# A change to a kernel

A Trainium2 kernel in raw Bass. Each change is traced through the code before it is run; then its result is given, and at the end why.

## The inputs

From the reference program:

~~~python
kernel_name = 'mk_decoder_preln_d2_seqx_r8_4de48b'
~~~

The reference program's inputs, by name, type and shape:

~~~text
x: float32 [64, 64, 256]
ctx_512: float32 [64, 64, 64]
L0_attn_norm_scale: float32 [256]
L0_attn_in_proj_w: float32 [256, 1284]
L0_attn_conv_weight: float32 [4, 512]
L0_attn_conv_bias: float32 [512]
L0_attn_A_log: float32 [4]
L0_attn_dt_bias: float32 [4]
L0_attn_D: float32 [512]
L0_attn_out_proj_w: float32 [512, 256]
L0_xattn_Wq: float32 [2048, 256]
L0_xattn_w_kc_q: float32 [16, 128, 192]
L0_xattn_w_kc_kv: float32 [16, 128, 64]
L0_xattn_W_qr: float32 [16, 192, 64]
L0_xattn_W_kr: float32 [16, 64, 64]
L0_xattn_Wo: float32 [256, 2048]
L0_ffn_Wr: float32 [256, 7]
L0_ffn_br: float32 [7]
L0_ffn_gate_bias: float32 [7]
L0_ffn_Wup: float32 [7, 256, 256]
L0_ffn_bup: float32 [7, 256]
L0_ffn_Wgate: float32 [7, 256, 256]
L0_ffn_bgate: float32 [7, 256]
L0_ffn_Wdown: float32 [7, 256, 256]
L0_ffn_bdown: float32 [7, 256]
L0_ffn_Wsu: float32 [256, 256]
L0_ffn_bsu: float32 [256]
L0_ffn_Wsg: float32 [256, 256]
L0_ffn_bsg: float32 [256]
L0_ffn_Wsd: float32 [256, 256]
L0_ffn_bsd: float32 [256]
L1_attn_time_decay: float32 [256]
L1_attn_time_first: float32 [256]
L1_attn_time_mix_key: float32 [1, 1, 256]
L1_attn_time_mix_value: float32 [1, 1, 256]
L1_attn_time_mix_receptance: float32 [1, 1, 256]
L1_attn_Wk: float32 [256, 256]
L1_attn_Wv: float32 [256, 256]
L1_attn_Wr: float32 [256, 256]
L1_attn_Wo: float32 [256, 256]
L1_ffn_gate_w: float32 [64, 256]
L1_ffn_mask_up_w: float32 [8, 256, 8]
L1_ffn_gate_proj_w: float32 [8, 176, 256]
L1_ffn_up_proj_w: float32 [8, 176, 256]
L1_ffn_down_proj_w: float32 [8, 256, 176]
L1_ffn_inv_map: int32 [8, 8]
~~~

## The kernel

This version passes the check below. Parts that the changes do not touch are left out, as marked.

~~~python
from contextlib import ExitStack
import numpy as np
import concourse.bass as bass
from concourse import mybir
# ... lines 5 to 10 stand in the diff
NT = 32
TB = 2
# ... lines 13 to 18 stand in the diff
NH = 16
NEG = -1.0e38
class Call:
    def __init__(self, select, args, kwargs):
# ... lines 23 to 28 stand in the diff
    n = 1
    for d in ap.shape[1:]:
        n *= d
    return n
def pointers(args):
    return sum(not isinstance(a, (int, float)) and a is not None and len(a.shape) == 2 and a.shape[1] == 1
               for a in args)
class Lengths:
    def matmul(self, out, lhsT, rhs, **_):
        return 4 * width(rhs) / 2.4
    def transpose(self, out, in_, ident):
        return 108
    def activation(self, out, in_, func, bias=0.0, **_):
        return 70 + width(out) / 1.2 + 93 * pointers([bias])
# ... lines 43 to 60 left out
    tensor_tensor_scan = scan
class PoolLengths(Lengths):
    def tensor_tensor(self, out, in0, in1, how):
        return 150 + width(out) * (2.1 if how != ALU.pow else 250)
    def tensor_scalar(self, out, *_):
# ... lines 66 to 71 stand in the diff
LAG = {"pe": 197, "act": 150, "dve": 128, "pool": 80, "sp": 2500}
class Ins:
    def __init__(self, queue, call, after, lane, job):
        self.queue, self.call, self.after, self.lane, self.job = queue, call, after, lane, job
        self.sem, self.step, self.value, self.end, self.used = None, 1, 0, None, False
class Queue:
    def __init__(self, name, sem, lengths):
        self.name, self.sem, self.lengths = name, sem, lengths
        self.lanes, self.pending, self.lane, self.job = {}, {}, -1, 0
        self.order = []
    def wait(self, *tokens):
        self.pending.setdefault(self.lane, []).extend(x for x in tokens if x is not None)
    def put(self, call, *tokens):
        self.wait(*tokens)
        ins = Ins(self, call, self.pending.pop(self.lane, []), self.lane, self.job)
        ins.sem = self.sem
        self.lanes.setdefault(self.lane, []).append(ins)
        return ins
    def dma(self, call, sem, *tokens):
        ins = self.put(call, *tokens)
        ins.sem, ins.step, ins.used = sem, 16, True
        return ins
    @property
    def last(self):
        lane = self.lanes.get(self.lane)
        return lane[-1] if lane else None
    def play(self, eng):
        seen = {}
        for ins in self.order:
            for dep in ins.after:
                if seen.get(id(dep.sem), 0) < dep.value:
                    seen[id(dep.sem)] = dep.value
                    eng.wait_ge(dep.sem, dep.value)
            done = ins.call.on(eng)
            if ins.used:
                done.then_inc(ins.sem, ins.step)
def order(queues):
    clock = {q: 0.0 for q in queues}
    heads = {(q, lane): 0 for q in queues for lane in q.lanes}
    ready = {}
    counts = {}
    table = [0]
    def other(ins):
        t = TABLES.get(ins.call.args[2], 0) if ins.queue.name == "act" else 0
        return t if t != table[0] else 0
    left = sum(len(v) for q in queues for v in q.lanes.values())
    while left:
        best = None
        for (q, lane), n in heads.items():
            ins = q.lanes[lane][n] if n < len(q.lanes[lane]) else None
            if ins is None:
                continue
            at = ready.get(ins)
            if at is None:
                at = 0.0
                for dep in ins.after:
# ... lines 128 to 134 stand in the diff
            key = (max(at, clock[q]) + (SWITCH_NS if other(ins) else 0), ins.job)
            if best is None or key < best[0]:
                best = (key, q, lane, ins)
        assert best is not None, "the lanes wait for each other"
        (start, _), q, lane, ins = best
        heads[(q, lane)] += 1
        length = ins.call.on(q.lengths)
        if other(ins):
# ... lines 143 to 145 left out
        ins.end = clock[q]
        q.order.append(ins)
        left -= 1
    for q in queues:
        for ins in q.order:
            for dep in ins.after:
                dep.used = True
    for q in queues:
        for ins in q.order:
            if ins.used:
# ... lines 156 to 162 stand in the diff
}
def build(nc, t, out):
    ctx = ExitStack()
    with ctx:
        def sb(name, n, parts=P, dt=F32):
            return ctx.enter_context(nc.sbuf_tensor(name, [parts, n], dt))
        sems = {}
        def sem(name):
            if name not in sems:
                sems[name] = ctx.enter_context(nc.semaphore(name))
            return sems[name]
        SB = {n: sb("c_" + n, w) for n, w in {**CONSTS, **PARAMS}.items()}
        X = sb("X", NT * 256)[:, :].rearrange("p (t c) -> p t c", t=NT)
        Aw = sb("Aw", 2 * 1024)[:, :].rearrange("p (k n) -> p k n", k=2)
        Bw = sb("Bw", 8 * 256)[:, :].rearrange("p (h n) -> p h n", h=8)
        BIG = sb("BIG", 12448)
# ... lines 179 to 186 stand in the diff
        banks = [ctx.enter_context(nc.psum_tensor(f"ps{i}", [P, 512], F32)) for i in range(8)]
        def program():
            T = Queue("pe", sem("s_pe"), Lengths())
            V = Queue("dve", sem("s_dve"), Lengths())
            A = Queue("act", sem("s_act"), Lengths())
            G = Queue("pool", sem("s_pool"), PoolLengths())
            S = Queue("sp", sem("s_sp"), Lengths())
            queues = (T, V, A, G, S)
            ident = SB["ident"][:, :]
            loads = {}
            def load(name, dst, src, wait=()):
                s = sem("l_" + name)
                S.wait(*wait)
# ... lines 200 to 203 left out
            def load_x(n):
                xsem.append(S.dma(op(lambda e: e.dma_start, X[:, 4 * n:4 * n + 4, :],
                    t["x"][512 * n:512 * n + 512, :].rearrange("(t p) c -> p t c", p=P)),
                      sem(f"l_x{n}")))
            load_x(0)
            for name in ("convw", "convb", "dskip", "alog", "dtb", "tri", "gt", "w_out"):
                load(name, SB[name][:, :], t[name])
# ... lines 211 to 217 stand in the diff
            moe_b = BIG[:, 12288:12320].rearrange("p (a e k) -> p a e k", a=2, e=8)
            moe_r = BIG[:, 12320:12334].rearrange("p (k n) -> p k n", k=2)
            WG = BIG[:, 0:5632].rearrange("p (k n) -> p k n", k=2)
            WD = BIG[:, 5632:8448].rearrange("p (k n) -> p k n", k=11)
            MG = BIG[0:64, 8448:11264]
            MW = BIG[:, 11264:11392].rearrange("p (k n) -> p k n", k=2)
            GW = BIG[:, 11392:11520].rearrange("p (k n) -> p k n", k=2)
            PM = BIG[0:64, 11520:11584]
# ... lines 226 to 229 left out
            mix = SB["mix"][:, :].rearrange("p (m k) -> p m k", m=3)
            omx = om[:, :].rearrange("p (m k) -> p m k", m=3)
            td65v = td65[:, :].rearrange("p (k b s) -> p k b s", k=2, b=NB)
            tdf = SB["tdf"]
            def mm(out_ap, lhsT, rhs, start, stop):
                return op(lambda e: e.matmul, out_ap, lhsT, rhs, start=start, stop=stop, skip_group_check=True)
            half = V.put(op(lambda e: e.memset, mhalf[:, :], -0.5))
            win_ok = []
            V.wait(loads["w_in"], loads["nscale"])
            for k in range(2):
                win_ok.append(V.put(op(lambda e: e.tensor_scalar, w_in[:, k, :], w_in[:, k, :],
                    SB["nscale"][:, k:k + 1], None, ALU.mult)))
            win_ok = win_ok[-1]
            ea = A.put(op(lambda e: e.activation, acst[:, 0:4], SB["alog"][:, :], ACT.Exp), loads["alog"])
            a_ok = V.put(op(lambda e: e.tensor_scalar, acst[:, 4:8], acst[:, 0:4], -1.0, None, ALU.mult), ea)
            jobs = [0]
            class Thread:
                def __init__(self, i):
                    self.i, self.done, self.at = i, [], 0
# ... lines 249 to 254 stand in the diff
                    T.wait(self.free[b])
                    return b, banks[b]
                def start(self, blk=None, rank=0):
                    jobs[0] += 1
                    for q in queues:
                        q.lane, q.job = self.i, jobs[0]
                    self.ao = self.so = 0
                    for q in (V, G, S):
                        q.wait(*self.done)
                    if blk is not None:
                        for q in (V, G):
                            q.wait(*xdone.get(blk, ()))
                def cut(self, n, parts=P):
                    self.ao += n
                    assert self.ao <= ARENA, self.ao
                    return arenas[self.i][0:parts, self.ao - n:self.ao]
                def sm(self, n):
                    self.so += n
                    assert self.so <= SMALL, self.so
                    return stores[self.i][:, self.so - n:self.so]
                def end(self, blk=None):
                    self.done = [q.last for q in (T, V, A, G)]
                    if blk is not None:
                        xdone[blk] = list(self.done)
                    for q in queues:
                        q.lane, q.job = -1, 0
            xdone = {}
            threads = [Thread(i) for i in range(NTH)]
            def norm(th, blk, hview, rms=None):
                st = th.sm(12).rearrange("p (t c) -> p t c", t=TB)
                mv = th.sm(4).rearrange("p (t c) -> p t c", t=TB)
                w = th.sm(16).rearrange("p (a t) -> p a t", t=TB)
                V.wait(xsem[blk * TB // 4])
# ... lines 288 to 298 left out
                V.wait(g)
# ... lines 300 to 308 left out
            def turned(th, h, ready, dst):
                b, ps = th.bank()
                T.wait(loads["ident"])
                for k in range(2):
                    for i in range(TB):
                        tok = T.put(op(lambda e: e.transpose, ps[:, k * 256 + i * P:k * 256 + i * P + P],
                    h[:, i, k * P:k * P + P], ident), ready)
                th.free[b] = c = A.put(op(lambda e: e.activation, dst, ps[:, :].rearrange("p (k n) -> p k n", k=2)
                    if len(dst.shape) == 3 else
                    ps[:, :].rearrange("p (k b s) -> p k b s", k=2, b=NB),
                    ACT.Copy), tok)
                return c
            def stage1(th, blk):
                th.start(blk)
                t0 = blk * TB
                hl = th.cut(512).rearrange("p (t c) -> p t c", t=TB)
                h = th.cut(512).rearrange("p (t c) -> p t c", t=TB)
                hT = th.cut(512).rearrange("p (k n) -> p k n", k=2)
# ... lines 327 to 329 left out
                hn = norm(th, blk, lambda i, x: [(hl[:, i, :], x)], lambda i: h[:, i, :])
                xa = G.put(op(lambda e: e.tensor_tensor, X[:, t0:t0 + TB, :], X[:, t0:t0 + TB, :], hl[:, :, :], ALU.add), hn)
                ht = turned(th, h, hn, hT[:, :, :])
                dz = th.sm(64).rearrange("p (a c) -> p a c", a=8)
                b, ps = th.bank()
                T.wait(ht, win_ok)
# ... lines 336 to 344 left out
                v2 = V.put(op(lambda e: e.tensor_scalar, dz[:, 4, :], dz[:, 0, :], 0.0, None, ALU.max))
# ... lines 346 to 352 left out
                V.wait(loads["convw"], loads["convb"])
                for g in range(2):
# ... lines 355 to 360 left out
                    for f in range(2):
                        ff = 2 * g + f
                        src = ps[:, f * 256:f * 256 + 256]
# ... lines 364 to 389 left out
                T.wait(loads["tri"])
                for i in range(TB):
# ... lines 392 to 394 left out
                    E = cv[:, 2 * i:2 * i + 2, :].rearrange("p a (b n) -> p (a b) n", b=2)
# ... lines 396 to 399 left out
                    A.wait(xa)
                    th.free[b] = xt_ok = A.put(op(lambda e: e.activation,
                    xt[:, :, :], ps[:, :].rearrange("p (f n) -> p f n", f=4), ACT.Copy), tok)
                    G.wait(dt_ok, loads["gt"], bc_mm)
                    for f in range(4):
                        gh = G.put(op(lambda e: e.tensor_scalar, Gh[:, f, :], SB["gt"][:, :],
                                      dz[:, 6, 4 * i + f:4 * i + f + 1], 1.0, ALU.mult, ALU.mult))
                    b, ps2 = th.bank()
                    cb = T.put(mm(ps2[:, 0:P], BC[:, 0, ts], BC[:, 1, ts], True, True), bc_ok)
                    th.free[b] = cm = V.put(op(lambda e: e.tensor_tensor, cbm, ps2[:, 0:P], SB["tri"][:, :], ALU.mult),
                                            cb, loads["tri"])
# ... lines 411 to 422 left out
                    V.wait(loads["dskip"])
# ... lines 424 to 434 left out
            def products(th, hf):
# ... lines 436 to 446 left out
                for name, dst, src in (("wqr", wqr, t["wqr"][:, hs, :]), ("wkr", wkr, t["wkr"][:, hs, :]),
                                       ("wkcq", wkcq, t["wkcq"][:, :, hs, :]), ("wq", wq, t["wq"][:, hs, :]),
                                       ("wkc", wkc, t["wkc"][:, hs, :]), ("wo", wo, t["wo"][:, hs, :])):
                    L[name] = S.dma(op(lambda e: e.dma_start, dst, src), sem(f"l_{name}{hf}"))
# ... lines 451 to 496 left out
            def stage2(th, blk):
                th.start(blk)
                t0 = blk * TB
# ... lines 500 to 507 left out
                hT = pt_[:, 512:1024].rearrange("p (k n) -> p k n", k=2)
# ... lines 509 to 511 left out
                hn = norm(th, blk, lambda i, x: [(h[:, i, :], x)])
                cosb = SB["cos"][:, :].unsqueeze(1).broadcast_to([P, NB, 64])
                r1 = G.put(op(lambda e: e.tensor_tensor, R1[:, :, :], CT[:, :, :], cosb, ALU.mult), ct, loads["cos"], loads["sin"])
# ... lines 515 to 522 left out
                ht = turned(th, h, hn, hT[:, :, :])
# ... lines 524 to 528 left out
                T.wait(*pre_done)
# ... lines 530 to 539 left out
                for i in range(TB):
                    mxs = th.sm(16)
                    sms = th.sm(16)
                    for g in range(2):
# ... lines 544 to 549 left out
                        dst = Pm[:, 4 * g:4 * g + 4, :].rearrange("p h (e l) -> p (h e) l", e=2)
                        V.wait(pv_read)
# ... lines 552 to 555 left out
                    dst, dst, sms[:, 8 * g:8 * g + 8].unsqueeze(2).broadcast_to([P, 8, 64]), ALU.mult), v)
# ... lines 557 to 559 left out
                        A.wait(pv_read)
# ... lines 561 to 572 left out
                    th.free[b] = V.put(op(lambda e: e.tensor_tensor, X[:, t0 + i, :], ps[:, 0:256], X[:, t0 + i, :],
                    ALU.add), tok)
                th.end(blk)
            def load_moe():
                w = ()
                load("moe_r", moe_r, t["moe_r"], w)
                load("moe_b", moe_b, t["moe_b"], w)
                load("bdn", bdn[:, :], t["bdn"], w)
# ... lines 581 to 596 stand in the diff
                        tok = T.put(mm(ps[:, 8 * i:8 * i + 7], hT[:, k, i * P:i * P + P], moe_r[:, k, :],
                                       k == 0, k == 1), ht, loads["moe_r"])
                r = lambda n: th.sm(TB * n).rearrange("p (t n) -> p t n", t=TB)
                gl, W, W2, t8, ms, t2, gm, pr, mx, sm = (r(7), r(13), r(13), r(8), r(7), r(7), r(7), r(8), r(1), r(1))
                z = G.put(op(lambda e: e.memset, W[:, :, 7:13], 3.0e38))
                z = G.put(op(lambda e: e.memset, pr[:, :, 7:8], 1.0))
                bc = lambda n: SB[n][:, :].unsqueeze(1).broadcast_to([P, TB, 7])
                th.free[b] = v = V.put(op(lambda e: e.tensor_tensor,
                    gl[:, :, :], ps[:, 0:16].rearrange("p (t n) -> p t n", t=TB)[:, :, 0:7], bc("rb"), ALU.add),
                    tok, loads["rb"], loads["gb"])
                v = V.put(op(lambda e: e.tensor_tensor, W[:, :, 0:7], gl[:, :, :], bc("gb"), ALU.add), v, z)
                for i in range(TB):
# ... lines 609 to 614 stand in the diff
                v = V.put(op(lambda e: e.tensor_reduce, mx[:, :, 0], gm[:, :, :], AX, ALU.max), v)
                v = V.put(op(lambda e: e.tensor_tensor, gm[:, :, :], gm[:, :, :], mx[:, :, :].broadcast_to([P, TB, 7]),
                    ALU.subtract), v)
                a = A.put(op(lambda e: e.activation, gm[:, :, :], gm[:, :, :], ACT.Exp), v)
                v = V.put(op(lambda e: e.tensor_reduce, sm[:, :, 0], gm[:, :, :], AX, ALU.add), a)
# ... lines 620 to 688 stand in the diff
                t0 = blk * TB
                h = th.cut(512).rearrange("p (t c) -> p t c", t=TB)
                pad = lambda: th.cut(2 * NB * 65)
                flat = {}
                def p4(n):
# ... lines 694 to 696 left out
                H = p4("H")
                mx = [f4() for _ in range(3)]
                K, MX, E1, E2, GV = (p4(n) for n in ("K", "MX", "E1", "E2", "GV"))
                Vv = f4()
                C = mx[1]
# ... lines 702 to 707 stand in the diff
                for m in range(3):
                    for k in range(2):
                        g = G.put(op(lambda e: e.tensor_scalar, mx[m][:, k, :, :], H[:, k, :, 0:64], omx[:, m, k:k + 1], 1.0,
                                     ALU.mult, ALU.mult), ht, om_ok)
                        mok = V.put(op(lambda e: e.scalar_tensor_tensor, mx[m][:, k, :, :], H[:, k, :, 1:65],
                    mix[:, m, k:k + 1], mx[m][:, k, :, :],
                    ALU.mult, ALU.add), g)
# ... lines 715 to 719 left out
                    src = ps[:, :].rearrange("p (k b s) -> p k b s", k=2, b=NB)
# ... lines 721 to 729 left out
                pv, cu = slice(0, 64), slice(1, 65)
# ... lines 731 to 739 left out
                V.wait(vok)
# ... lines 741 to 775 left out
            def stage5(th, blk):
                th.start(blk)
                t0 = blk * TB
# ... lines 779 to 792 left out
                mk = SB["mk"][:, :].unsqueeze(2).broadcast_to([P, 8, 64])
                G.wait(loads["mk"], loads["mv"])
# ... lines 795 to 802 left out
                hn = norm(th, blk, views)
# ... lines 804 to 815 left out
                for i in range(TB):
                    mxs = th.sm(32).rearrange("p (g k) -> p g k", g=4)
                    sms = th.sm(32).rearrange("p (g k) -> p g k", g=4)
                    def scores(g):
                        b, ps = th.bank()
                        tok = T.put(mm(ps[:, :], QB[:, i, g, :], BK[:, i, :, :], True, True), qb, bk)
                        V.wait(tr[g % 2])
# ... lines 823 to 827 left out
                    for g in range(4):
# ... lines 829 to 834 left out
                        A.wait(ptr[g % 2])
# ... lines 836 to 853 left out
            def load_ffn():
                w = tuple(moe_last)
                load("WG", WG, t["wg"].rearrange("p (k n) -> p k n", k=2), w)
                load("MW", MW, t["mw"].rearrange("p (k n) -> p k n", k=2), w)
                load("GW", GW, t["gw"].rearrange("p (k n) -> p k n", k=2), w)
                load("WD", WD, t["wd"].rearrange("p (k n) -> p k n", k=11), w)
            def prep_ffn(th):
# ... lines 861 to 866 left out
                pm = V.put(op(lambda e: e.tensor_scalar, PM, f[:, 3, :], SB["eid"][0:64, 0:1], None, ALU.is_equal),
                           v, loads["eid"], *moe_last)
# ... lines 869 to 879 left out
            def stage6(th, blk):
                th.start(blk)
                t0 = blk * TB
                h = th.cut(512).rearrange("p (t c) -> p t c", t=TB)
                hT = th.cut(512).rearrange("p (k n) -> p k n", k=2)
                r = lambda n: th.cut(TB * n).rearrange("p (t n) -> p t n", t=TB)
                sc, we, t8 = r(64), r(64), r(8)
                mx = th.sm(32)
# ... lines 888 to 894 left out
                hn = norm(th, blk, lambda i, x: [(h[:, i, :], x)])
                ht = turned(th, h, hn, hT[:, :, :])
# ... lines 897 to 915 left out
                T.wait(*ffn_ok)
# ... lines 917 to 939 left out
                for i in range(TB):
                    ts = slice(i * P, i * P + P)
                    for g in range(8):
# ... lines 943 to 948 left out
                        V.wait(agr)
# ... lines 950 to 970 left out
            s_out = sem("s_out")
            om_ok = V.put(op(lambda e: e.tensor_scalar, om[:, :], SB["mix"][:, :], -1.0, 1.0, ALU.mult, ALU.add),
                          loads["mix"])
            tdn, tfn = acst[:, 16:18], SB["tdf"][:, 2:4]
            a = A.put(op(lambda e: e.activation, acst[:, 12:14], SB["tdf"][:, 0:2], ACT.Exp), loads["tdf"])
            v = V.put(op(lambda e: e.tensor_scalar, tdn, acst[:, 12:14], -1.0, None, ALU.mult), a)
            z = G.put(op(lambda e: e.memset, td65[:, :], 0.0))
            for k in range(2):
                v = V.put(op(lambda e: e.tensor_scalar, td65v[:, k, :, 1:65], td65v[:, k, :, 1:65], tdn[:, k:k + 1],
# ... lines 980 to 994 stand in the diff
        @block.vector
        def _(eng):
            V.play(eng)
        @block.scalar
        def _(eng):
            A.play(eng)
# ... lines 1001 to 1024 stand in the diff
    f = np.float32
    inv = (f(1.0) / np.power(f(10000.0), np.arange(0, 64, 2, dtype=f) / f(64))).astype(f)
    fr = np.arange(64, dtype=f)[:, None] * inv[None, :]
    s, c = np.repeat(np.sin(fr), 2, axis=-1).astype(f), np.repeat(np.cos(fr), 2, axis=-1).astype(f)
    s[:, :32] = -s[:, :32]
    col = np.arange(64)
    return {
        "ident": np.eye(128, dtype=f),
        "tri": (same & (i[:, None] <= i[None, :])).astype(f),
        "gt": (same & (i[:, None] > i[None, :])).astype(f),
        "cos": np.ascontiguousarray(np.concatenate([c, c])), "sin": np.ascontiguousarray(np.concatenate([s, s])),
        "mv": ((i[:, None] // 64) == ((col[None, :] // 8) % 2)).astype(f),
# ... lines 1037 to 1042 stand in the diff
    from concourse.bass_utils import run_bass_kernel_spmd
    a = {k: np.asarray(v) for k, v in inputs.items()}
    def ks(w, k=2):
        n = w.shape[-1]
        return w.reshape(k, 128, n).transpose(1, 0, 2).reshape(128, k * n)
    def rep(v):
        return np.broadcast_to(v.reshape(1, -1), (128, v.size))
# ... lines 1050 to 1070 left out
    up = np.concatenate([L0("ffn_Wup"), L0("ffn_Wsu")[None]])
# ... lines 1072 to 1103 left out
~~~

## The check

Each version is built for the chip and then run in the instruction-level simulator with its race detector on. The run must end, and the outputs must be finite and agree with the reference within bounds. A version can fail by a data race, a semaphore race, a deadlock, NaN or inf, wrong values, a read of memory that it has not written, or a refusal by the build. The simulator fills memory that was never written with NaN and refuses most reads of bytes that still belong to an earlier tile.

## Change 1, to the kernel above

~~~diff
--- before.py
+++ after.py
@@ -5,6 +5,8 @@
 ALU = mybir.AluOpType
 ACT = mybir.ActivationFunctionType
 F32 = mybir.dt.float32
+U32 = mybir.dt.uint32
+NJ = 70
 I32 = mybir.dt.int32
 AX = mybir.AxisListType.X
 P = 128
@@ -13,6 +15,7 @@
 NB = 4
 NBLK = NT // TB
 NTH = 3
+LATER1, LATER2 = 8, 3
 ARENA = 5680
 SMALL = 400
 LANE_BANKS = [(0, 1, 2), (3, 4, 5), (6, 7)]
@@ -23,6 +26,11 @@
         self.select, self.args, self.kwargs = select, args, kwargs
     def on(self, eng):
         return self.select(eng)(*self.args, **self.kwargs)
+class Made(Call):
+    def __init__(self, fn, ns):
+        self.fn, self.ns, self.args = fn, ns, (None, None, None)
+    def on(self, eng):
+        return self.ns if isinstance(eng, Lengths) else self.fn(eng)
 def op(select, *args, **kwargs):
     return Call(select, args, kwargs)
 def width(ap):
@@ -66,6 +74,8 @@
         return 150 + width(out) * 1.5
     def memset(self, out, _):
         return 40 + width(out) * 0.85
+    def indirect_dma_start(self, *_):
+        return 1000
 TABLES = {ACT.Exp: 1, ACT.Silu: 2, ACT.Ln: 3}
 TABLE_NS = 1283
 SWITCH_NS = 1283
@@ -128,7 +138,7 @@
                     if dep.end is None:
                         at = None
                         break
-                    at = max(at, dep.end + LAG[dep.queue.name] + (60 if q.name == "pe" else 0))
+                    at = max(at, dep.end + (LAG["sp"] if dep.step == 16 else LAG[dep.queue.name]) + (60 if q.name == "pe" else 0))
                 if at is None:
                     continue
                 ready[ins] = at
@@ -156,7 +166,8 @@
                 counts[id(ins.sem)] = counts.get(id(ins.sem), 0) + ins.step
                 ins.value = counts[id(ins.sem)]
     return max(clock.values())
-CONSTS = {"ident": 128, "tri": 128, "gt": 128, "cos": 64, "sin": 64, "mv": 64, "mk": 8, "mg": 8, "eid": 1}
+CONSTS = {"ident": 128, "tri": 128, "gt": 128, "cos": 64, "sin": 64, "mv": 64, "mk": 8, "mg": 8, "eid": 1,
+          "lt": 128, "one": 128, "jj": 70}
 PARAMS = {
     "w_in": 2 * 1284, "nscale": 2, "convw": 16, "convb": 4, "dskip": 4, "alog": 4, "dtb": 4, "w_out": 4 * 256,
     "rb": 7, "gb": 7, "mix": 6, "tdf": 4, "w_kvro": 8 * 256,
@@ -179,8 +190,17 @@
         acst = sb("acst", 64)
         mhalf = sb("mhalf", 8)
         td65 = sb("td65", 2 * NB * 65)
+        zrow = sb("zrow", 256)
         om = sb("om", 6)
         invt = sb("invt", 64, 64, I32)
+        MS = sb("MS", 224)[:, :].rearrange("p (e t) -> p e t", e=7)
+        PR = sb("PR", 224)[:, :].rearrange("p (e t) -> p e t", e=7)
+        pAB = sb("pAB", 64)[:, :].rearrange("p (a t) -> p a t", a=2)
+        posi = sb("posi", 64, P, U32)[:, :].rearrange("p (a t) -> p a t", a=2)
+        tei = sb("tei", 2 * NJ, P, I32)[:, :].rearrange("p (a t) -> p a t", a=2)
+        hd = nc.dram_tensor("rows_by_token", (NT * P, 256), F32).ap()
+        hs_d = nc.dram_tensor("rows_by_slot", (NJ * P, 256), F32).ap()
+        ys_d = nc.dram_tensor("results_by_slot", (NJ * P, 256), F32).ap()
         bdn = sb("bdn", 256, 8)
         arenas = [sb(f"arena{i}", ARENA) for i in range(NTH)]
         stores = [sb(f"small{i}", SMALL) for i in range(NTH)]
@@ -211,7 +231,7 @@
             load_x(1)
             for n in range(2, 8):
                 load_x(n)
-            for name in ("cos", "sin", "mv", "mk", "mg", "eid", "rb", "gb", "mix", "tdf", "w_kvro"):
+            for name in ("cos", "sin", "lt", "one", "jj", "mv", "mk", "mg", "eid", "rb", "gb", "mix", "tdf", "w_kvro"):
                 load(name, SB[name][:, :], t[name])
             load("invt", invt[:, :], t["invt"])
             UP, UG, UD = (BIG[:, 4096 * n:4096 * n + 4096].rearrange("p (e k n) -> p e k n", e=8, k=2) for n in range(3))
@@ -249,6 +269,7 @@
                     self.banks = LANE_BANKS[i]
                     self.free = {b: None for b in self.banks}
                     self.csem = sem(f"s_ctx{i}")
+                    self.rsem, self.wsem, self.gsem = sem(f"s_rd{i}"), sem(f"s_wr{i}"), sem(f"s_sw{i}")
                 def bank(self):
                     b = self.banks[self.at % len(self.banks)]
                     self.at += 1
@@ -581,16 +602,15 @@
                 for e in range(8):
                     load(f"moe{e}", BIG[:, 0:12288].rearrange("p (a e n) -> p a e n", a=3, e=8)[:, :, e, :],
                          t["moe_w"][:, e, :].rearrange("p (a n) -> p a n", a=3), w)
-            def stage3(th, blk):
+            def stage3(th, blk, shared=True):
                 th.start(blk)
                 t0 = blk * TB
                 h = th.cut(512).rearrange("p (t c) -> p t c", t=TB)
                 hT = th.cut(512).rearrange("p (k n) -> p k n", k=2)
-                U = [th.cut(512).rearrange("p (k n) -> p k n", k=2) for _ in range(2)]
-                Z = [th.cut(512).rearrange("p (k n) -> p k n", k=2) for _ in range(2)]
-                pT = th.cut(256, 8)
                 hn = norm(th, blk, lambda i, x: [(h[:, i, :], x)])
                 ht = turned(th, h, hn, hT[:, :, :])
+                rows_st.append(S.dma(op(lambda e: e.dma_start, hd[t0 * P:(t0 + TB) * P, :].rearrange("(t p) c -> p t c", p=P),
+                                        h[:, :, :]), th.wsem, hn))
                 b, ps = th.bank()
                 for i in range(TB):
                     for k in range(2):
@@ -609,6 +629,7 @@
                     v1 = V.put(op(lambda e: e.max, t8[:, i, :], W[:, i, :]), v)
                     v1 = V.put(op(lambda e: e.match_replace, W2[:, i, :], t8[:, i, :], W[:, i, :], -3.3e38), v1)
                 v = V.put(op(lambda e: e.tensor_tensor, ms[:, :, :], W2[:, :, 0:7], W[:, :, 0:7], ALU.not_equal), v1)
+                V.put(op(lambda e: e.tensor_copy, MS[:, :, t0:t0 + TB], ms.rearrange("p t e -> p e t")), v)
                 v = V.put(op(lambda e: e.tensor_scalar, t2[:, :, :], ms[:, :, :], 1e30, -1e30, ALU.mult, ALU.add), v)
                 v = V.put(op(lambda e: e.tensor_tensor, gm[:, :, :], gl[:, :, :], ms[:, :, :], ALU.mult), v)
                 v = V.put(op(lambda e: e.tensor_tensor, gm[:, :, :], gm[:, :, :], t2[:, :, :], ALU.add), v)
@@ -620,69 +641,228 @@
                 v = V.put(op(lambda e: e.reciprocal, sm[:, :, :], sm[:, :, :]), v)
                 prob = V.put(op(lambda e: e.tensor_tensor, pr[:, :, 0:7], gm[:, :, :], sm[:, :, :].broadcast_to([P, TB, 7]),
                     ALU.mult), v)
-                ups, downs = {}, [None] * 2
-                zfree = [None] * 2
-                def up(x):
-                    b, ps = th.bank()
-                    for f in range(2):
-                        for k in range(2):
-                            tok = T.put(mm(ps[:, f * 256:f * 256 + 256], UP[:, x, k, f * P:f * P + P], hT[:, k, :],
-                                           k == 0, k == 1), ht, loads[f"moe{x}"])
-                    A.wait(loads["moe_b"], zfree[x % 2])
-                    for f in range(2):
-                        a = A.put(op(lambda e: e.activation, U[x % 2][:, f, :], ps[:, f * 256:f * 256 + 256], ACT.Identity,
-                    bias=moe_b[:, 0, x, f:f + 1]), tok)
-                    th.free[b] = ups[x] = a
-                up(7)
-                order = [7, 0, 1, 2, 3, 4, 5, 6]
-                U_of = {}
-                for n, x in enumerate(order):
-                    b, ps = th.bank()
-                    u = U[x % 2]
-                    for f in range(2):
-                        for k in range(2):
-                            tok = T.put(mm(ps[:, f * 256:f * 256 + 256], UG[:, x, k, f * P:f * P + P], u[:, k, :],
-                                           k == 0, k == 1), ups[x])
-                    zz = Z[n % 2]
-                    A.wait(downs[n % 2])
-                    for f in range(2):
-                        a = A.put(op(lambda e: e.activation, zz[:, f, :], ps[:, f * 256:f * 256 + 256], ACT.Silu,
-                    bias=moe_b[:, 1, x, f:f + 1]), tok)
-                    th.free[b] = a
-                    zfree[x % 2] = zr = G.put(op(lambda e: e.tensor_tensor, zz[:, :, :], zz[:, :, :], u[:, :, :], ALU.mult), a)
-                    if n < 7:
-                        up(order[n + 1])
-                    if n == 1:
-                        b, ps = th.bank()
-                        for i in range(TB):
-                            tok = T.put(op(lambda e: e.transpose, ps[0:8, i * P:i * P + P], pr[:, i, :], ident), prob)
-                        th.free[b] = pt = V.put(op(lambda e: e.tensor_copy, pT, ps[0:8, 0:256]), tok)
-                    b, ps = th.bank()
-                    for i in range(TB):
-                        for k in range(2):
-                            last = k == 1 and n != 2
-                            tok = T.put(mm(ps[:, i * 256:i * 256 + 256], zz[:, k, i * P:i * P + P], UD[:, x, k, :],
-                                           k == 0, last), zr)
-                    downs[n % 2] = tok
-                    if n == 0:
-                        for i in range(TB):
-                            v = V.put(op(lambda e: e.tensor_tensor, X[:, t0 + i, :], ps[:, i * 256:i * 256 + 256],
-                    X[:, t0 + i, :], ALU.add), tok)
-                    else:
-                        for i in range(TB):
-                            v = V.put(op(lambda e: e.scalar_tensor_tensor,
-                    X[:, t0 + i, :], ps[:, i * 256:i * 256 + 256], pr[:, i, x:x + 1], X[:, t0 + i, :],
-                    ALU.mult, ALU.add), tok, prob, V.last)
-                    th.free[b] = v
+                routed.append(V.put(op(lambda e: e.tensor_copy, PR[:, :, t0:t0 + TB],
+                                       pr[:, :, 0:7].rearrange("p t e -> p e t")), prob))
+                b, ps = th.bank()
+                pT = th.cut(256, 8)
+                for i in range(TB):
+                    tok = T.put(op(lambda e: e.transpose, ps[0:8, i * P:i * P + P], pr[:, i, :], ident), prob)
+                th.free[b] = pt = V.put(op(lambda e: e.tensor_copy, pT, ps[0:8, 0:256]), tok)
                 b, ps = th.bank()
                 for i in range(TB):
                     tok = T.put(mm(ps[:, i * 256:i * 256 + 256], pT[:, i * P:i * P + P], bdn[:, :], True, True),
                                 pt, loads["bdn"])
+                th.free[b] = v = V.put(op(lambda e: e.tensor_tensor,
+                    X[:, t0:t0 + TB, :], ps[:, :].rearrange("p (t n) -> p t n", t=TB), X[:, t0:t0 + TB, :], ALU.add),
+                    tok)
+                if shared:
+                    shared_expert(th, t0, hT, ht, v)
+                th.end(blk)
+                th.done.append(rows_st[blk])
+            def shared_later(th, blk):
+                th.start(blk)
+                t0 = blk * TB
+                h = th.cut(512).rearrange("p (t c) -> p t c", t=TB)
+                hT = th.cut(512).rearrange("p (k n) -> p k n", k=2)
+                ld = S.dma(op(lambda e: e.dma_start, h[:, :, :],
+                              hd[t0 * P:(t0 + TB) * P, :].rearrange("(t p) c -> p t c", p=P)), th.rsem, rows_st[blk])
+                ht = turned(th, h, ld, hT[:, :, :])
+                shared_expert(th, t0, hT, ht, None)
+                th.end(blk)
+            def shared_expert(th, t0, hT, ht, xv):
+                u = th.cut(512).rearrange("p (k n) -> p k n", k=2)
+                zz = th.cut(512).rearrange("p (k n) -> p k n", k=2)
+                b, ps = th.bank()
+                for f in range(2):
+                    for k in range(2):
+                        tok = T.put(mm(ps[:, f * 256:f * 256 + 256], UP[:, 7, k, f * P:f * P + P], hT[:, k, :],
+                                       k == 0, k == 1), ht, loads["moe7"])
+                A.wait(loads["moe_b"])
+                for f in range(2):
+                    a = A.put(op(lambda e: e.activation, u[:, f, :], ps[:, f * 256:f * 256 + 256], ACT.Identity,
+                                 bias=moe_b[:, 0, 7, f:f + 1]), tok)
+                th.free[b] = a
+                b, ps = th.bank()
+                for f in range(2):
+                    for k in range(2):
+                        tok = T.put(mm(ps[:, f * 256:f * 256 + 256], UG[:, 7, k, f * P:f * P + P], u[:, k, :],
+                                       k == 0, k == 1), a)
+                for f in range(2):
+                    a = A.put(op(lambda e: e.activation, zz[:, f, :], ps[:, f * 256:f * 256 + 256], ACT.Silu,
+                                 bias=moe_b[:, 1, 7, f:f + 1]), tok)
+                th.free[b] = a
+                zr = V.put(op(lambda e: e.tensor_tensor, zz[:, :, :], zz[:, :, :], u[:, :, :], ALU.mult), a)
+                b, ps = th.bank()
+                for i in range(TB):
+                    for k in range(2):
+                        tok = T.put(mm(ps[:, i * 256:i * 256 + 256], zz[:, k, i * P:i * P + P], UD[:, 7, k, :],
+                                       k == 0, k == 1), zr)
                 th.free[b] = V.put(op(lambda e: e.tensor_tensor,
                     X[:, t0:t0 + TB, :], ps[:, :].rearrange("p (t n) -> p t n", t=TB), X[:, t0:t0 + TB, :], ALU.add),
-                    tok, V.last)
-                th.end(blk)
+                    tok, xv)
+            rows_st, routed, tabled, scattered, stored = [], [], [], [], []
+            def clear_slots():
+                z = G.put(op(lambda e: e.memset, zrow[:, :], 0.0))
+                hv = hs_d.rearrange("(j p) c -> p j c", p=P)
+                for c in range(0, NJ, 14):
+                    cleared.append(S.dma(op(lambda e: e.dma_start, hv[:, c:c + 14, :],
+                                            zrow[:, :].unsqueeze(1).broadcast_to([P, 14, 256])), sem("s_clr"), z))
+            cleared = []
+            def tables(th):
+                th.start()
+                w = lambda: th.cut(224)
+                tot, exc, pos, t1, t2, one = (w() for _ in range(6))
+                e3 = lambda a: a.rearrange("p (e t) -> p e t", e=7)
+                te3 = lambda a: a.rearrange("p (e t) -> p t e", e=7)
+                s_ = th.sm(100)
+                Cp, n, kp, E, base = s_[:, 0:8], s_[:, 8:15], s_[:, 16:23], s_[:, 24:31], s_[:, 32:39]
+                z7 = s_[:, 40:47]
+                mxa, mxb = th.cut(32), th.cut(32)
+                ni = th.cut(16)
+                le = th.cut(NJ * 7)
+                te = th.cut(NJ)
+                msf, prf = MS.rearrange("p e t -> p (e t)"), PR.rearrange("p e t -> p (e t)")
+                z = G.put(op(lambda e: e.memset, one, 1.0))
+                z = G.put(op(lambda e: e.memset, s_[:, 0:48], 0.0))
+                b, ps = th.bank()
+                T.wait(loads["lt"], loads["one"], *routed)
+                T.put(mm(ps[:, 0:224], SB["lt"][:, :], msf, True, True))
+                tok = T.put(mm(ps[:, 256:480], SB["one"][:, :], msf, True, True))
+                v = V.put(op(lambda e: e.tensor_copy, tot, ps[:, 256:480]), tok)
+                v = V.put(op(lambda e: e.tensor_tensor_scan, exc, one, tot, 0.0, ALU.mult, ALU.add), v, z)
+                v = V.put(op(lambda e: e.tensor_copy, Cp[:, 1:8], e3(exc)[:, :, 31]), v)
+                v = V.put(op(lambda e: e.tensor_tensor, exc, exc, tot, ALU.subtract), v)
+                v = V.put(op(lambda e: e.tensor_tensor, n, Cp[:, 1:8], Cp[:, 0:7], ALU.subtract), v)
+                v = V.put(op(lambda e: e.tensor_scalar, n, n, 127.0, None, ALU.add), v)
+                nii = ni[:, 0:7].bitcast(I32)
+                v = V.put(op(lambda e: e.tensor_copy, nii, n), v)
+                v = V.put(op(lambda e: e.tensor_scalar, nii, nii, 7, 7, ALU.arith_shift_right,
+                             ALU.logical_shift_left), v)
+                v = V.put(op(lambda e: e.tensor_copy, kp, nii), v)
+                v = V.put(op(lambda e: e.tensor_tensor_scan, E, z7, kp, 0.0, ALU.add, ALU.add), v)
+                v = V.put(op(lambda e: e.tensor_tensor, base, E, kp, ALU.subtract), v)
+                v = V.put(op(lambda e: e.tensor_tensor, base, base, Cp[:, 0:7], ALU.subtract), v)
+                v2 = V.put(op(lambda e: e.tensor_tensor, le.rearrange("p (j e) -> p j e", e=7),
+                              SB["jj"][:, :].unsqueeze(2).broadcast_to([P, NJ, 7]),
+                              E.unsqueeze(1).broadcast_to([P, NJ, 7]), ALU.is_ge), v, loads["jj"])
+                v2 = V.put(op(lambda e: e.tensor_reduce, te, le.rearrange("p (j e) -> p j e", e=7), AX, ALU.add), v2)
+                v2 = V.put(op(lambda e: e.tensor_scalar, te, te, 6.0, 512.0, ALU.min, ALU.mult), v2)
+                v2 = V.put(op(lambda e: e.tensor_copy, tei[:, 0, :], te), v2)
+                v2 = V.put(op(lambda e: e.tensor_scalar, te, te, 2.0 / 512.0, None, ALU.mult), v2)
+                te_ok = V.put(op(lambda e: e.tensor_copy, tei[:, 1, :], te), v2)
+                v = V.put(op(lambda e: e.tensor_tensor, pos, exc, ps[:, 0:224], ALU.add), v)
+                th.free[b] = v
+                v = V.put(op(lambda e: e.tensor_tensor, e3(pos), e3(pos),
+                             base.unsqueeze(2).broadcast_to([P, 7, 32]), ALU.add), v)
+                v = V.put(op(lambda e: e.tensor_scalar, t1, msf, -1.0e6, 1.0e6, ALU.mult, ALU.add), v)
+                v = V.put(op(lambda e: e.tensor_tensor, t1, t1, pos, ALU.add), v)
+                v = V.put(op(lambda e: e.tensor_reduce, mxa, te3(t1), AX, ALU.min), v)
+                v = V.put(op(lambda e: e.scalar_tensor_tensor, t2, pos, 1.0, msf, ALU.add, ALU.mult), v)
+                v = V.put(op(lambda e: e.tensor_reduce, mxb, te3(t2), AX, ALU.max), v)
+                v = V.put(op(lambda e: e.tensor_copy, posi[:, 0, :], mxa), v)
+                v = V.put(op(lambda e: e.tensor_tensor, e3(t1), e3(t1), mxa.unsqueeze(1).broadcast_to([P, 7, 32]),
+                             ALU.is_equal), v)
+                v = V.put(op(lambda e: e.tensor_tensor, e3(t2), e3(t2), mxb.unsqueeze(1).broadcast_to([P, 7, 32]),
+                             ALU.is_equal), v)
+                v = V.put(op(lambda e: e.tensor_scalar, mxb, mxb, 1.0, None, ALU.subtract), v)
+                pos_ok = V.put(op(lambda e: e.tensor_copy, posi[:, 1, :], mxb), v)
+                v = V.put(op(lambda e: e.tensor_tensor, t1, t1, prf, ALU.mult), v)
+                v = V.put(op(lambda e: e.tensor_reduce, pAB[:, 0, :], te3(t1), AX, ALU.add), v)
+                v = V.put(op(lambda e: e.tensor_tensor, t2, t2, prf, ALU.mult), v)
+                v = V.put(op(lambda e: e.tensor_reduce, pAB[:, 1, :], te3(t2), AX, ALU.add), v)
+                tabled.extend((te_ok, pos_ok, v))
+                th.end()
+            def scatter(th, n):
+                th.start()
+                h = th.cut(2048).rearrange("p (t c) -> p t c", t=8)
+                ld = S.dma(op(lambda e: e.dma_start, h[:, :, :],
+                              hd[n * 1024:n * 1024 + 1024, :].rearrange("(t p) c -> p t c", p=P)), th.rsem, *rows_st)
+                for i in range(8):
+                    for a in range(2):
+                        idx = bass.IndirectOffsetOnAxis(ap=posi[:, a, 8 * n + i:8 * n + i + 1], axis=0)
+                        g = G.dma(op(lambda e: e.indirect_dma_start, hs_d, idx, h[:, i, :], None), th.gsem,
+                                  ld, tabled[1], *cleared)
+                scattered.append(g)
+                th.end()
+                th.done.append(g)
+            regs = {}
+            def expert_load(q, lane, row, j):
+                def fn(eng):
+                    regs[q.name, lane] = eng.value_load(tei[0:1, row, j:j + 1], min_val=0,
+                                                        max_val=3072 if row == 0 else 12)
+                return Made(fn, 300)
+            def expert_mm(lane, out_ap, lhsT, base, start, stop):
+                return Made(lambda eng: eng.matmul(out_ap, lhsT, BIG[:, bass.ds(regs["pe", lane] + base, 256)],
+                                                   start=start, stop=stop, skip_group_check=True), 427)
+            def expert_act(lane, out_ap, in_ap, func, base):
+                m = Made(lambda eng: eng.activation(out_ap, in_ap, func,
+                                                    bias=BIG[:, bass.ds(regs["act", lane] + base, 1)]), 280)
+                m.args = (None, None, func)
+                return m
+            def experts(th, js):
+                th.start()
+                B = {}
+                for j in js:
+                    cu = lambda: th.cut(256)
+                    B[j] = dict(h=cu(), hT=cu(), u=cu(), uT=cu(), g=cu(), z=cu())
+                    B[j]["ld"] = S.dma(op(lambda e: e.dma_start, B[j]["h"], hs_d[j * P:j * P + P, :]), th.rsem,
+                                       *scattered)
+                for j in js:
+                    turn_rows(th, B[j], "h", "hT", B[j]["ld"])
+                for step, (src, dst, w0, out) in enumerate((("hT", "u", 0, "uT"), ("uT", "g", 4096, "z"),
+                                                            ("z", "h", 8192, None))):
+                    for j in js:
+                        T.wait(tabled[0], *(loads[f"moe{e}"] for e in range(7)))
+                        T.put(expert_load(T, th.i, 0, j))
+                        b, ps = th.bank()
+                        T.wait(B[j][src + "_ok"])
+                        for k in range(2):
+                            tok = T.put(expert_mm(th.i, ps[:, 0:256], B[j][src][:, k * P:k * P + P],
+                                                  w0 + k * 256, k == 0, k == 1))
+                        th.free[b] = B[j][dst + "_ok"] = V.put(op(lambda e: e.tensor_copy, B[j][dst], ps[:, 0:256]),
+                                                               tok)
+                    for j in js:
+                        if out is None:
+                            stored.append(S.dma(op(lambda e: e.dma_start, ys_d[j * P:j * P + P, :], B[j]["h"]),
+                                                th.wsem, B[j]["h_ok"]))
+                            continue
+                        b, ps = th.bank()
+                        for k in range(2):
+                            tok = T.put(op(lambda e: e.transpose, ps[:, k * P:k * P + P],
+                                           B[j][dst][:, k * P:k * P + P], ident), B[j][dst + "_ok"])
+                        A.wait(tabled[0], loads["moe_b"])
+                        A.put(expert_load(A, th.i, 1, j))
+                        for k in range(2):
+                            a = A.put(expert_act(th.i, B[j][out][:, k * P:k * P + P], ps[:, k * P:k * P + P],
+                                                 ACT.Identity if step == 0 else ACT.Silu,
+                                                 12288 + 16 * step + k), tok)
+                        th.free[b] = a
+                        if step == 1:
+                            a = G.put(op(lambda e: e.tensor_tensor, B[j]["z"], B[j]["z"], B[j]["uT"], ALU.mult), a)
+                        B[j][out + "_ok"] = a
+                th.end()
                 moe_last.extend(th.done)
+                th.done.append(stored[-1])
+            def turn_rows(th, bj, src, dst, ready):
+                b, ps = th.bank()
+                for k in range(2):
+                    tok = T.put(op(lambda e: e.transpose, ps[:, k * P:k * P + P], bj[src][:, k * P:k * P + P], ident),
+                                ready)
+                th.free[b] = bj[dst + "_ok"] = A.put(op(lambda e: e.activation, bj[dst], ps[:, 0:256], ACT.Copy), tok)
+            def combine(th, blk, ya, yb):
+                t0 = blk * TB
+                for i in range(TB):
+                    for a, y in enumerate((ya, yb)):
+                        idx = bass.IndirectOffsetOnAxis(ap=posi[:, a, t0 + i:t0 + i + 1], axis=0)
+                        g = G.dma(op(lambda e: e.indirect_dma_start, y[:, i * 256:i * 256 + 256], None, ys_d, idx),
+                                  th.gsem, tabled[1], *stored)
+                v = None
+                for i in range(TB):
+                    for a, y in enumerate((ya, yb)):
+                        v = V.put(op(lambda e: e.scalar_tensor_tensor, X[:, t0 + i, :], y[:, i * 256:i * 256 + 256],
+                                     pAB[:, a, t0 + i:t0 + i + 1], X[:, t0 + i, :], ALU.mult, ALU.add),
+                                  g, v, tabled[2])
+                return v
             moe_last = []
             def stage4(th, blk):
                 th.start(blk)
@@ -702,6 +882,7 @@
                 D = h.rearrange("p k (b s) -> p k b s", b=NB)
                 for n, w, val in (("H", H, 0.0), ("K", K, NEG), ("E1", E1, 0.0), ("E2", E2, 0.0), ("GV", GV, 0.0)):
                     z = G.put(op(lambda e: e.memset, w[:, :, :, 0:1], val))
+                V.wait(combine(th, blk, mx[1].rearrange("p k b s -> p (k b s)"), mx[2].rearrange("p k b s -> p (k b s)")))
                 hn = norm(th, blk, lambda i, x: [(h[:, i, :], x)])
                 A.wait(z)
                 ht = turned(th, h, hn, H[:, :, :, 1:65])
@@ -980,15 +1161,22 @@
                              None, ALU.add), v, z)
             td_ok = G.put(op(lambda e: e.memset, td65v[:, :, :, 0:1], NEG), v)
             load_moe()
-            plan(threads, products, (stage1, stage2, stage3, stage4, stage5), load_ffn, prep_ffn, stage6)
+            clear_slots()
+            plan(threads, products, stage1, stage2, stage3, shared_later, tables, scatter, experts, stage4, stage5,
+                 load_ffn, prep_ffn, stage6)
             return queues
         T, V, A, G, S = program()
         print("estimated", order((T, V, A, G, S)) / 1000)
         block = ctx.enter_context(nc.Block())
+        totals = {}
         @block.sync
         def _(eng):
             S.play(eng)
-            eng.wait_ge(sem("s_out"), 16 * NT)
+            for ins in S.order + G.order:
+                if ins.step == 16:
+                    totals[id(ins.sem)] = (ins.sem, ins.value)
+            for s_, value in totals.values():
+                eng.wait_ge(s_, value)
         @block.tensor
         def _(eng):
             T.play(eng)
@@ -1001,24 +1189,41 @@
         @block.gpsimd
         def _(eng):
             G.play(eng)
-def plan(lanes, products, stages, load_ffn, prep_ffn, last):
+def plan(lanes, products, stage1, stage2, stage3, shared_later, tables, scatter, experts, stage4, stage5, load_ffn,
+         prep_ffn, stage6):
     turn = [0]
     def lane():
         turn[0] += 1
         return lanes[turn[0] % len(lanes)]
-    n = len(stages)
-    for d in range(NBLK + n - 1):
+    for d in range(NBLK + 2):
         if d in (0, 1):
             products(lane(), 2 * d)
             products(lane(), 2 * d + 1)
-        for s in range(n):
-            if 0 <= d - s < NBLK:
-                stages[s](lane(), d - s)
-        if d == NBLK + 1:
-            load_ffn()
+        if d < NBLK:
+            stage1(lane(), d)
+        if 0 <= d - 1 < NBLK:
+            stage2(lane(), d - 1)
+        if 0 <= d - 2 < NBLK:
+            stage3(lane(), d - 2, d - 2 < NBLK - LATER1 - LATER2)
+    tables(lane())
+    for n in range(4):
+        scatter(lane(), n)
+    for b in range(NBLK - LATER1 - LATER2, NBLK - LATER2):
+        shared_later(lane(), b)
+    for j in range(0, NJ, 2):
+        experts(lane(), (j, j + 1))
+    for b in range(NBLK - LATER2, NBLK):
+        shared_later(lane(), b)
+    load_ffn()
+    for d in range(NBLK + 2):
+        if d < NBLK:
+            stage4(lane(), d)
+        if 0 <= d - 1 < NBLK:
+            stage5(lane(), d - 1)
+        if d == 1:
             prep_ffn(lane())
-    for b in range(NBLK):
-        last(lane(), b)
+        if 0 <= d - 2 < NBLK:
+            stage6(lane(), d - 2)
 def constants():
     i = np.arange(128)
     same = (i[:, None] // 64) == (i[None, :] // 64)
@@ -1037,6 +1242,9 @@
         "mk": (((i[:, None] % 64) // 8) == np.arange(8)[None, :]).astype(f),
         "mg": (((i[:, None] % 64) // 8) == np.arange(8)[None, :]).astype(f),
         "eid": i[:, None].astype(f),
+        "lt": (i[:, None] < i[None, :]).astype(f),
+        "one": np.ones((128, 128), f),
+        "jj": np.ascontiguousarray(np.broadcast_to((np.arange(NJ, dtype=f) * 128)[None, :], (128, NJ))),
     }
 def kernel(**inputs):
     import concourse.bacc as bacc
~~~

### Trace

1. Hunks in order.
- `Made`: calls with a register loaded at run time. `order()` lag is now 2500 for any 16-step dependency.
- Constants `lt`, `one`, `jj`. SBUF `zrow, MS, PR, pAB, posi, tei`. DRAM `hd, hs_d, ys_d`.
- Per-lane semaphores `rsem`, `wsem`, `gsem`.
- `stage3` loses its 8-expert loop. It stores rows to `hd`, fills `MS`/`PR`, adds the down bias, and optionally runs expert 7.
- New `shared_later`, `shared_expert`, `clear_slots`, `tables`, `scatter`, `experts`, `combine`.
- `moe_last.extend(th.done)` moves from `stage3` to `experts`.
- `stage4` calls `combine`. SP's tail waits on every DMA total. `plan` is rewritten.

2. Space. BIG 49792, X 32768, Aw and Bw 16384, arenas 68160, smalls 4800, PARAMS 22792, CONSTS 3676, older small tensors 3672, new tensors 3888 bytes. The sum is 205932 of about 212,800, so it fits with about 6,900 bytes spare.

3. Table arithmetic. `lt` gives the count of selected tokens on lower partitions, and `one` gives the total per column. `exc` is scanned over (e, t), then reduced by `tot`. `n+127`, shifted right and left by 7, pads each expert to 128. At most floor((8192+7*127)/128) = 70 tiles result, equal to `NJ`. Slots are unique, so the scatter has no duplicate index. `t1` equals `pos` for a selected expert and is at least 1e6 otherwise. Its minimum and the maximum of `t2` give the two slots. `tei` row 0 is 512*min(e,6), at most 3072; row 1 is 2*min(e,6), at most 12. Both match the `value_load` bounds. Whether the shift pair on int32 takes immediates 7 and 7 exactly as written is not something the Trainium skill settles for this builder; raw-bit mode makes it plausible.

4. Who writes before the first read? `MS` and `PR` are copied on V in `stage3`, and `tables` has `T.wait(..., *routed)` where each routed token is the later of the two copies on V. `hs_d` is cleared by 5 DMAs of 14 tiles, all 70, and scatter waits `*cleared`. `ys_d` is stored for j = 0..69. The padding slots are zero rows, hence finite. `Cp[:,0]` and `z7` come from the memset on `s_[:, 0:48]`, and the scan waits `z`; `one` is an earlier Pool memset, and each Q7 core takes instructions in order. No unwritten read appears.

5. Expert data flow. j=0, step 0: lhsT is `hT` [c, tok], rhs is BIG[base + k*256], which matches `p (e k n)` with 512 columns per expert. The transpose puts features on partitions, so the bias column 12288+2e+k is right. Step 1 uses 4096 and 12304+2e+k, and `z *= uT`. Step 2 uses 8192. The result goes to `h`, whose earlier content was read by the first transposes. The register key `(q.name, lane)` follows the issue order of that lane. `value_load` on PE and ACT waits `tabled[0]`. The algebra holds.

6. Shared semaphores. In `experts`, both loads use `th.rsem` and neither waits for the other, so both can be in flight. With prior count c, tile j waits c+16 and tile j+1 waits c+32. The skill's DMA page warns that increments of a second DMA in flight can fill the first's count, so the c+16 wait does not prove that tile j has landed. Is this always reported? The simulator may complete same-queue DMAs in order; the printed lines do not decide it. This stays a real weakness, possible as a semaphore race. The intermediate `s_clr` and `stored` waits are followed by the full total in the same wait list, so their consumers are safe in the end.

7. `stage3` stores: `rows_st[blk]` joins `th.done`, and the next job of that lane makes S wait for it, so `wsem` there counts one DMA at a time. Scatter sends 16 DMAs on `gsem`, and only the last, the full total, is waited for. `combine` waits the last of 4 gathers, again the total. These close.

8. `combine` targets `mx[1]` and `mx[2]`, 512 columns each. G's first instruction of the job waits `done`; the later Pool writes to `mx` wait `ht`, which follows `hn`, which follows `V.wait(combine(...))`. X is updated in a chain through `v`, and X of earlier jobs is covered by `xdone` in `start(blk)`. Ordered.

9. BIG reuse. `load_ffn` has `w = tuple(moe_last)` and loads `WG` into BIG[:, 0:5632] and `WD` into BIG[:, 5632:8448]. Who still reads those bytes? UP is BIG[:, 0:4096], so `UP[:, 7]` is columns 3584 to 4096, inside `WG`. UG begins at 4096, so `UG[:, 7]` is 7680 to 8192, inside `WD`. `UD[:, 7]` is 11776 to 12288 and lies clear of both.

10. Which readers are in `moe_last`? Only `experts` extends it, after its `th.end()`. In `plan`, blocks 5..12 run `shared_later` before the experts, and each lane's later expert jobs follow them. Then come 35 expert jobs, and then `for b in range(NBLK - LATER2, NBLK): shared_later(lane(), b)`, blocks 13, 14, 15, one on each lane. `shared_later` ends with `th.end(blk)` and extends nothing. Only then does `load_ffn()` run. Before the change `moe_last` came with `stage3`, the job that held the shared expert; that protection did not move to `shared_later`.

11. Could anything else order the `WG` write after those matmuls? Take the lane whose final expert job ends last in PE order. Its `shared_later` loads `h` only after S has waited for `th.done`, which includes `stored[-1]`, then transposes, then reads `UP[:, 7, k, ...]` on PE. `WG` waits only for T, V, A and G tokens of expert jobs, all reached before those reads. Being behind the `h` load on SP would order issue only, not the matmuls that follow on PE. The `h` load needs one store and one load latency first, so `WG` can even be landing while `UP[7]` is read. The printed part of `load` has only `S.wait(*wait)`; four of its lines are left out, but they receive no other token for this call. The DMA write and PE read of columns 3584 to 4096 are therefore unordered, and `WD` against `UG[7]` likewise.

12. `prep_ffn` writes `PM` at 11520 to 11584 after `*moe_last`. That is `UD` of expert 6, whose readers are the expert jobs, so it is covered. `MW` and `GW` lie at 11264 to 11520, `UD` of expert 6 as well, also covered.

13. Weighing. The `WG`/`WD` load over the shared expert's weights is unordered on every schedule, since the missing token belongs to jobs created after the last `moe_last` extension. The paired `rsem` loads come earlier in time but depend on how completion is modelled, so they rank second, as a semaphore race. Wrong values would follow if the race went unflagged. The forecast is a data race on BIG.

Verdict before the run: it fails with a data race (chance of passing: 10 in 100).

### Result

The version failed with a semaphore race.

~~~text
SemaphoreRace: PE (I-4669) waits for semaphore $144 s_rd1 >= 80, which can be met by SP (I-330) (incremented it to 80) and also by SP (I-331) (incremented it to 96): on hardware the wait may pass after either.
~~~

## Trying a fix

Step 6 found this: PE's wait s_rd1 >= 80 counts I-330, while the pair's second load, I-331, raises it to 96. Step 6's dismissal of s_clr and stored is not proved; it may be that their intermediate waits race alike. Totals avoid all three. The patch also adds the token steps 9 to 11 miss.

~~~diff
--- before.py
+++ after.py
@@ -670,4 +670,5 @@
                 shared_expert(th, t0, hT, ht, None)
                 th.end(blk)
+                moe_last.extend(th.done)
             def shared_expert(th, t0, hT, ht, xv):
                 u = th.cut(512).rearrange("p (k n) -> p k n", k=2)
@@ -782,5 +783,5 @@
                         idx = bass.IndirectOffsetOnAxis(ap=posi[:, a, 8 * n + i:8 * n + i + 1], axis=0)
                         g = G.dma(op(lambda e: e.indirect_dma_start, hs_d, idx, h[:, i, :], None), th.gsem,
-                                  ld, tabled[1], *cleared)
+                                  ld, tabled[1], *cleared[-1:])
                 scattered.append(g)
                 th.end()
@@ -809,5 +810,5 @@
                                        *scattered)
                 for j in js:
-                    turn_rows(th, B[j], "h", "hT", B[j]["ld"])
+                    turn_rows(th, B[j], "h", "hT", B[js[-1]]["ld"])
                 for step, (src, dst, w0, out) in enumerate((("hT", "u", 0, "uT"), ("uT", "g", 4096, "z"),
                                                             ("z", "h", 8192, None))):
@@ -856,5 +857,5 @@
                         idx = bass.IndirectOffsetOnAxis(ap=posi[:, a, t0 + i:t0 + i + 1], axis=0)
                         g = G.dma(op(lambda e: e.indirect_dma_start, y[:, i * 256:i * 256 + 256], None, ys_d, idx),
-                                  th.gsem, tabled[1], *stored)
+                                  th.gsem, tabled[1], *stored[1::2])
                 v = None
                 for i in range(TB):
~~~

Both transposes now wait for the pair's full count, the scatters for 80 on s_clr, and the gathers for each pair's second store. The next job's DMAs on a lane follow those counts. The WG and WD loads now follow the last shared_later matmuls. No space is added, and the new waits point only to earlier jobs. The remaining risk is a hidden fault in the indirect DMAs or the table arithmetic, neither of which the stopped run reached. Chance of passing: 62 in 100.

The patched version passed the check.

The run confirms the patch as a whole; no hunk was tested alone, and the patched version was not run on a chip. It cures the paired-load fault, giving up an overlap: the first tile's transpose now also waits for the second load. That "intermediate waits race alike" was shown by no run. "neither of which the stopped run reached" is unsupported: in the printed code the reported loads come after `tables` and the scatters. "the new waits point only to earlier jobs" is false for one wait: the first tile's transpose now waits for `B[js[-1]]["ld"]`, a load of its own job. That makes no cycle, because both loads of the pair are put before the transposes and wait for none of them.

## Why change 1 failed

An increment that a wait did not count is safe when ordered after that wait, or after the increments that it counted. The second load of a pair was neither. Before the change this pair did not exist: `stage3` read its rows from SBUF. The Trainium skill's "DMA: Bandwidth & Descriptors" page adds that a second DMA in flight can fill the first one's count, so a chip could transpose stale rows.

The overlap of steps 9 to 11 has its own rule: a load over old weights must wait for every job that reads them. `moe_last` did that while `stage3` held the shared expert. No run shows that fault by itself.

The trace in hindsight. Step 6 found the pair and the values c+16 and c+32, then left them undecided with "The simulator may complete same-queue DMAs in order". Queue order does not settle it: a DMA's packets may be spread over several engines, so the second load's increments on some of them can land before the first load's on others. The check also names a semaphore race as a failure of its own.

Step 13 then ranked the pair second, although it said these loads "come earlier in time". The `load_ffn` overlap can arise only after all 35 expert jobs.

Step 6 also called the `s_clr` and `stored` consumers safe because a full total follows. That protects the data, but leaves lower waits which later increments may meet. The message does not name them, and no run shows whether the `stored` ones would be refused; the `s_clr` ones stand before the scatters, which the reported loads wait for, and were not reported. The patched version drops them by waiting for `cleared[-1:]` and `stored[1::2]`.

The finding of steps 9 to 11 follows from the printed code, if the four left-out lines of `load` add no wait for those matmuls. The patched version closes it with `moe_last.extend(th.done)`.

To carry over. When a change issues two DMAs on one semaphore and waits for each separately, check that the second DMA is held back until the first one has completed or its wait has passed. If it is not, the lower wait can already be a semaphore race, even when both DMAs are on one queue.
